# A change to a kernel

A Trainium2 kernel in raw Bass. Each change is traced through the code before it is run; then its result is given, and at the end why.

## The inputs

From the reference program:

~~~python
kernel_name = 'mk_flamingo_gated_d2_seqx_r8_1b9f37'
~~~

The reference program's inputs, by name, type and shape:

~~~text
x: float32 [16, 128, 256]
ctx_1024: float32 [16, 128, 128]
mask_BxS2_bf1: bool [16, 128]
g_xattn: float32 [2]
g_ffn: float32 [2]
L0_xattn_Wq: float32 [256, 2048]
L0_xattn_Wk: float32 [128, 2048]
L0_xattn_Wv: float32 [128, 2048]
L0_xattn_Wo: float32 [2048, 256]
L0_xattn_gq: float32 [128]
L0_xattn_gk: float32 [128]
L0_ffn_gate_W_packed: int32 [2048, 128]
L0_ffn_gate_scales: float32 [2048, 8]
L0_ffn_up_W_packed: int32 [2048, 128]
L0_ffn_up_scales: float32 [2048, 8]
L0_ffn_down_W_packed: int32 [256, 1024]
L0_ffn_down_scales: float32 [256, 64]
L1_xattn_Wq: float32 [256, 2048]
L1_xattn_Wk: float32 [128, 1024]
L1_xattn_Wv: float32 [128, 1024]
L1_xattn_Wo: float32 [2048, 256]
L1_ffn_W_router: float32 [8, 256]
L1_ffn_W_sgate: float32 [1, 256]
L1_ffn_Ws_gate_up: float32 [256, 1408]
L1_ffn_Ws_down: float32 [704, 256]
L1_ffn_We_gate_up: float32 [8, 256, 352]
L1_ffn_We_down: float32 [8, 176, 256]
~~~

## The kernel

This version passes the check below. Parts that the changes do not touch are left out, as marked.

~~~python
from contextlib import ExitStack
import concourse.bass as bass
from concourse import mybir
F32 = mybir.dt.float32
F32R = mybir.dt.float32r
I32 = mybir.dt.int32
U8 = mybir.dt.uint8
F8 = mybir.dt.float8e3
ALU = mybir.AluOpType
ACT = mybir.ActivationFunctionType
AX = mybir.AxisListType
P = 128
B = 16
D = 256
KD = D // P
H = 16
GB = 4
G = B // GB
N = GB * P
QH = 4
NQ = H // QH
EPS = 1e-5
MASKED = -float(2 ** 100)
SKV = 8
I_SH, I_MOE, E = 704, 176, 8
REST = I_SH % P
FULL = I_SH - REST
NF0 = 2048
def f32(ap):
    return ap.bitcast(F32)
class Core:
    def __init__(self, nc, ctx):
        self.nc, self.ctx = nc, ctx
        self.x = self.sb("x_sb", [P, B, D])
        self.ident = self.sb("ident", [P, P])
        self.gates = self.sb("gates", [P, 4])
        self.half = self.sb("half", [P, 16])
        self.bn, self.mv, self.rstd = self.sb("bn", [P, GB, 6]), self.sb("mv", [P, 7, GB]), self.sb("rstd", [P, GB])
        self.bank = [ctx.enter_context(nc.psum_tensor(f"bank{i}", [P, N], F32)) for i in range(8)]
        self.sems = []
        self.x_loaded = self.sem("x_loaded_first"), self.sem("x_loaded_rest")
    def sem(self, name):
        self.sems.append(self.nc.alloc_semaphore(name))
        return self.sems[-1]
    def recycle_semaphores(self, kept):
        self.nc.clear_and_free_semaphores([s for s in self.sems if s not in kept])
        self.sems = list(kept)
        self.nc.all_engine_barrier()
    def sb(self, name, shape, dt=F32):
        return self.ctx.enter_context(self.nc.sbuf_tensor(name, shape, dt))
    def two_views(self, name, shape, ctx):
        offset = (self.nc.sbuf_base + 31) // 32 * 32
        rounded = ctx.enter_context(self.nc.sbuf_tensor(f"{name}_lo", shape, F32R))
        return self.nc.alloc_sbuf_tensor_at(f"{name}_raw", shape, F32, offset=offset), rounded
def three_pass(nc, out, w, x, start, stop):
    nc.tensor.matmul(out, w[0], x[0], start=start, stop=False)
    nc.tensor.matmul(out, w[0], x[1], start=False, stop=False)
    return nc.tensor.matmul(out, w[1], x[0], start=False, stop=stop)
class TokenNorm:
    def __init__(self, nc, core, name, tiles=None):
        self.nc, self.core = nc, core
        self.bn, self.mv, self.rstd = tiles or (core.bn, core.mv, core.rstd)
        self.stats_ready, self.halves_ready, self.moments_ready, self.rstd_ready = self.sems = [
            core.sem(f"{n}_{name}") for n in ("stats_ready", "halves_ready", "moments_ready", "rstd_ready")]
    def statistics(self, dve, m):
        for b in range(GB):
            self.batch_statistics(m, b)
        self.moments(dve, m)
    def batch_statistics(self, m, b):
        self.nc.vector.bn_stats(self.bn[:, b, :], flat(self.core.x[:, bass.ds(m * GB + b, 1), :])).then_inc(self.stats_ready, 1)
# ... lines 71 to 83 left out
    def root(self, pool, m):
        pool.wait_ge(self.moments_ready, m + 1)
        self.nc.gpsimd.tensor_tensor(self.rstd[:, :], self.mv[:, 1, :], self.core.half[:, 0:GB], ALU.pow).then_inc(self.rstd_ready, 1)
    def normalise(self, dve, m, xn, ready):
        for b in range(GB):
            self.normalise_batch(dve, m, b, xn, ready)
    def normalise_batch(self, dve, m, b, xn, ready):
        if b == 0:
            dve.wait_ge(self.rstd_ready, m + 1)
        last = self.nc.vector.tensor_scalar(xn[:, b, :], flat(self.core.x[:, bass.ds(m * GB + b, 1), :]), self.mv[:, 0, b:b + 1],
                                            self.rstd[:, b:b + 1], ALU.subtract, ALU.mult)
        if b == GB - 1:
            last.then_inc(ready, 1)
def credit(name):
    return {"k_summed": 2, "pc_ready": 1, "out_read": 1}.get(name, 0)
def flat(ap):
    return ap.rearrange("p a b -> p (a b)")
class EarlyWeights:
    def __init__(self, nc, core, offset, a):
        def at(name, shape, first):
            return nc.alloc_sbuf_tensor_at(name, shape, F32, offset=offset + 4 * first)
        self.v, self.k, self.o = at("v_early", [P, SKV * P], 0), at("k_early", [P, SKV * P], SKV * P), at("o_early", [P, H, D], 2 * SKV * P)
        self.ctx = at("ctx_early", [P, B, P], 2 * SKV * P + H * D)
        self.loaded = {n: core.sem(f"{n}_early_loaded") for n in "vkoc"}
        self.a = a
    def load(self, sp):
        a = self.a
        sp.dma_start(self.v[:, :], a["L1_xattn_Wv"]).then_inc(self.loaded["v"], 16)
        sp.dma_start(self.k[:, :], a["L1_xattn_Wk"]).then_inc(self.loaded["k"], 16)
        sp.dma_start(self.ctx[:, :, :], a["ctx_1024"].rearrange("b s c -> s b c")).then_inc(self.loaded["c"], 16)
        sp.dma_start(self.o[:, :, :], a["L1_xattn_Wo"].rearrange("(h d) e -> d h e", d=P)).then_inc(self.loaded["o"], 16)
def prepare_attention(nc, core, layer, Wq, Wk, Wv, Wo, w, a, early, norm):
# ... lines 116 to 120 left out
    with ExitStack() as ctx:
        def sb(name, shape, dt=F32):
            return ctx.enter_context(nc.sbuf_tensor(f"{name}_p{layer}", shape, dt))
        def sem(name):
            return core.sem(f"{name}_p{layer}")
# ... lines 126 to 149 left out
        def is_product(n):
            return units[n][0] in ("vo", "m")
        def before(n):
            return sum(is_product(k) == is_product(n) for k in range(n))
# ... lines 154 to 177 left out
                def _(pool):
                    nc.gpsimd.memset(core.ident[:, :], 0.0).then_inc(zeroed, 1)
                    nc.gpsimd.memset(core.half[:, :], -0.5).then_inc(made, 1)
                    pool.wait_ge(zeroed, 1)
                    nc.gpsimd.affine_select(out=core.ident[:, :], in_=core.ident[:, :], compare_op=ALU.not_equal,
                                            fill=1.0, base=0, pattern=[[-1, P]], channel_multiplier=1).then_inc(ident_made, 1)
                    pool.wait_ge(made, 1)
                    pool.wait_ge(raw_hi, 2)
                    nc.gpsimd.tensor_tensor(w["q"][1][:, 1, :], q_raw[:, 1, :], f32(w["q"][0][:, 1, :]), ALU.subtract)
            else:
                @block.gpsimd
                def _(pool):
                    norm.root(pool, 0)
# ... lines 191 to 229 left out
            def target(kind, i, part):
                if kind == "vo":
                    return flat(w["vo"][part][:, 2 * i:2 * i + 2, :])
                return w["q"][part].rearrange("p k (h c) -> p h k c", c=P)[:, 2 * i:2 * i + 2, :, :]
            def bank_view(n, kind):
                return core.bank[n % 8][:, :].rearrange("p (h k c) -> p h k c", h=2, k=KD) if kind == "m" else core.bank[n % 8][:, :]
# ... lines 236 to 290 left out
    order = []
# ... lines 292 to 309 left out
    order = []
    def heads(names, i, k):
        group, j = divmod(k + i // GB - 1, NQ)
        if k + i // GB < G * NQ:
            order.extend((group, name, i % GB, j + 1) for name in names.split())
    def project(i, k):
        group, j = divmod(k - 1, NQ)
        if k < G * NQ:
            order.extend((group, name, i, j) for name in ("Q", "Qc"))
    def beside(words, g, routed):
        for word in words.split():
            name, i = word[:-1], int(word[-1])
            if name in ROUTE:
                if routed >= 0:
                    order.append((routed + 1, name, i, NQ - 1))
            elif name in NEXT:
                if g + 1 < G:
                    order.append((g, name, i, NQ - 1))
            elif g:
                order.append((g - 1, name, i, NQ))
# ... lines 330 to 366 left out
ROUTE = ("SR", "NA", "NM", "NB", "NX", "RT", "RL", "RS", "RQ", "RK", "PL", "SC")
NEXT = ("LNA", "LNB", "LA", "LM", "LB", "X", "CT", "CM", "CN")
PROJ = ("K", "Kc", "Kq", "Kr", "KN", "KH", "KT", "KTc", "Q", "Qc", "Qv", "Qq", "Qr", "Qp", "QT", "QTc")
RING = ("X", "CT", "K", "Q", "KT", "QT", "SR", "NX", "RT", "RK", "XF")
DRAINED = {"Kc": "K", "Qc": "Q", "Qv": "Q", "KTc": "KT", "QTc": "QT", "RL": "RT", "PL": "RK"}
def orders_of():
    def each(j, *names):
        return [(name, i, j) for i in range(4) for name in names]
# ... lines 375 to 391 left out
def attention(nc, core, layer, w, a, gate_up, norm, norm_after, packed, router):
    L = layer
    ctx_dram = a["ctx_1024"]
    with ExitStack() as ctx:
        def sb(name, shape, dt=F32):
            return ctx.enter_context(nc.sbuf_tensor(f"{name}_a{L}", shape, dt))
        def pair(name, shape):
            return [sb(f"{name}_{p}", shape, F32R) for p in ("hi", "lo")]
        sems = {}
        def sem(name):
            if name not in sems:
                sems[name] = core.sem(f"{name}_a{L}")
            return sems[name]
# ... lines 405 to 433 left out
        def out_of(b):
            return out_bank[b // 2][:, b % 2 * D:(b % 2 + 1) * D]
        def quads(g, j):
            return g * NQ + j
        def nth(per, m, i):
            return m * per + (i + 1)
        def round_of(name, g, j):
            if name in PROJ:
                return quads(g, j + 1)
            if name in NEXT:
                return g + 1
            if name in ROUTE:
                return max(g - 1, 0)
            if name == "E":
                return g
            return quads(g, j)
# ... lines 450 to 466 left out
        def walk(emit):
            if L == 0:
                for s in orders["start"]:
                    emit("start", -1, *s)
                with emit.engine.Fori(0, G - 1) as g:
                    for s in orders["body"]:
                        emit("body", g, *s)
                for s in orders["last"]:
                    emit("last", G - 1, *s)
            else:
                for g, *s in flat_order:
                    emit("flat", g, *s)
        def bank_of(part, g, name, i, j):
            fill = (DRAINED.get(name, name), i, j)
            if L == 0:
                return proj_bank[rings[part][1][fill]] if fill in rings[part][1] else None
            return proj_bank[flat_ring.index((g, *fill)) % 2] if (g, *fill) in flat_ring else None
# ... lines 484 to 486 left out
                def load(g):
                    src = ctx_dram[bass.ds(g * GB, GB)].rearrange("b s c -> s b c")
                    sp.dma_start(ctx_raw[:, :, :], src).then_inc(sem("ctx_loaded"), 16)
# ... lines 490 to 799 left out
def flamingo(nc, a, out):
    with ExitStack() as whole:
# ... lines 802 to 804 left out
        for layer in range(2):
# ... lines 806 to 809 left out
            else:
                whole.enter_context(nc.sbuf_tensor("router_space", [P, ROUTER_SPACE // 4], F32))
                router = Router(nc, core, a, shared_space)
            home = (nc.sbuf_base + 31) // 32 * 32
            with ExitStack() as ctx:
                def pair(name, shape):
                    return [ctx.enter_context(nc.sbuf_tensor(f"{name}_{p}{layer}", shape, F32R)) for p in ("hi", "lo")]
                def sb(name, shape, dt=F32):
                    return ctx.enter_context(nc.sbuf_tensor(f"{name}{layer}", shape, dt))
# ... lines 819 to 841 left out
class PackedWeights:
    BLOCK = 32
    CODE_BITS = 0xB8 - 256 << 24
    W = 3 * P
    def __init__(self, nc, core, a, offset):
        self.nc, self.a = nc, a
        def at(name, shape, dt=F32):
            tile = nc.alloc_sbuf_tensor_at(f"{name}_dq", shape, dt, offset=self.end)
            self.end += 4 * int(shape[1] if len(shape) == 2 else shape[1] * shape[2] * shape[3])
            return tile
        self.end = offset
        self.words = at("words", [P, NF0 // P, 3, P], I32)
        self.scale_raw = at("scale_raw", [P, 3 * P])
        self.scale = at("scale", [P, NF0 // P, 3, 8])
        self.loaded = core.sem("packed_loaded")
    def load(self, sp):
        a = self.a
        def rows(v):
            return v.rearrange("(t p) c -> p t c", p=P)
        for m, name in enumerate(("gate", "up")):
            sp.dma_start(self.words[:, :, m, :], rows(a[f"L0_ffn_{name}_W_packed"])).then_inc(self.loaded, 16)
            sp.dma_start(self.scale_raw[:, m * P:(m + 1) * P].rearrange("p (t c) -> p t c", c=8), rows(a[f"L0_ffn_{name}_scales"])).then_inc(self.loaded, 16)
        for e in range(KD):
            sp.dma_start(self.words[:, :, 2, e * (P // 2):(e + 1) * (P // 2)],
                         a["L0_ffn_down_W_packed"][e * P:(e + 1) * P].rearrange("p (t c) -> p t c", c=P // 2)).then_inc(self.loaded, 16)
        sp.dma_start(self.scale_raw[:, 2 * P:3 * P].rearrange("p (e c) -> p e c", e=KD),
                     a["L0_ffn_down_scales"].rearrange("(e p) c -> p e c", p=P)).then_inc(self.loaded, 16)
    LOADS = 7
# ... lines 870 to 873 left out
        def at(name, shape, *kinds):
            tiles = [nc.alloc_sbuf_tensor_at(f"{name}_{view}", shape, dt, offset=self.end) for view, dt in kinds]
            self.end += 4 * shape[1] * shape[2]
            return tiles
# ... lines 878 to 885 left out
    def load(self, dma, a):
        shared = a["L1_ffn_Ws_gate_up"].rearrange("(k c) n -> c k n", c=P)
        for half in range(2):
            dma.dma_start(self.ws_raw[:, :, half * FULL:(half + 1) * FULL], shared[:, :, half * I_SH:half * I_SH + FULL]).then_inc(self.loaded, 16)
            dma.dma_start(self.ws_raw[:, :, 2 * FULL + half * REST:2 * FULL + (half + 1) * REST],
                          shared[:, :, half * I_SH + FULL:(half + 1) * I_SH]).then_inc(self.loaded, 16)
        for k in range(KD):
            dma.dma_start(self.we_raw[:, k, :].rearrange("p (e n) -> p e n", e=E),
                          a["L1_ffn_We_gate_up"][:, k * P:(k + 1) * P, :].rearrange("e c n -> c e n")).then_inc(self.loaded, 16)
    def columns(self, i):
        return [slice(2 * FULL, 2 * I_SH)] if i == SLOTS - 1 else [slice(half * FULL + i * P, half * FULL + (i + 1) * P) for half in range(2)]
    def xt_of(self, part, k, m):
        return self.xt[part][:, m, k * N:(k + 1) * N]
    def transpose_tokens(self, m, k, bank):
        for b in range(GB):
            last = self.nc.tensor.transpose(bank[:, b * P:(b + 1) * P], self.router.pay[:, m * GB + b, k * P:(k + 1) * P], self.core.ident[:, :])
        last.then_inc(self.filled, 1)
    def tokens_hi(self, act, m, k, bank):
        act.wait_ge(self.filled, 2 * m + k + 1)
        self.nc.scalar.activation(self.xt_of(0, k, m), bank[:, :], ACT.Copy).then_inc(self.x_hi_ready, 1)
    def tokens_lo(self, dve, m, k, bank):
        dve.wait_ge(self.x_hi_ready, 2 * m + k + 1)
        self.nc.vector.tensor_tensor(self.xt_of(1, k, m), bank[:, :], f32(self.xt_of(0, k, m)), ALU.subtract).then_inc(self.released, 1)
    def weights_hi(self, act, i):
        if i == 0:
            act.wait_ge(self.loaded, 16 * 6)
        for cols in self.columns(i):
            self.nc.scalar.activation(self.ws[0][:, :, cols], self.ws_raw[:, :, cols], ACT.Copy).then_inc(self.ws_hi, 1)
    def weights_lo(self, dve, i):
        for half, cols in enumerate(self.columns(i)):
            dve.wait_ge(self.ws_hi, 2 * i + half + 1)
            last = self.nc.vector.tensor_tensor(self.ws[1][:, :, cols], self.ws_raw[:, :, cols], f32(self.ws[0][:, :, cols]), ALU.subtract)
        last.then_inc(self.ws_split, 1)
def feed_forward(nc, core, early, norm, packed):
    NT = NF0 // P
    LAG = 2
    with ExitStack() as ctx:
        def sb(name, shape, dt=F32):
            return ctx.enter_context(nc.sbuf_tensor(f"{name}_f0", shape, dt))
        def pair(name, shape):
            return [sb(f"{name}_{p}", shape, F32R) for p in ("hi", "lo")]
        sems = {}
        def sem(name):
            if name not in sems:
                sems[name] = core.sem(f"{name}_f0")
            return sems[name]
# ... lines 932 to 936 left out
        def xt_of(part, k, m):
            return xt[part][:, bass.ds((m * KD + k) * N, N)]
# ... lines 939 to 946 left out
        def out_of(b):
            return out_bank[b // 2][:, b % 2 * D:(b % 2 + 1) * D]
        ahead = {3: ["LNA 0"], 5: ["LNB 0"], 7: ["X 0", "X 1"]}
        late = {10: ["LNA 0"], 12: ["LNB 0"], 14: ["X 0", "X 1"]}
        def steps(*words, groups=0):
            return [(word.split()[0], int(word.split()[1]), groups) for word in words]
        def dequantised(i):
            return steps(*([f"CO {i + 4}"] if i + 4 < NT else []), *([f"VA {i + 3}"] if i + 3 < NT else []),
                         *([f"DG {i + 2}", f"DD {i + 2}"] if i + 2 < NT else []))
        def group_order(finish, prepare):
            rest = ["FLUSH 0"] + [f"D {i}" for i in range(NT - LAG, NT)]
            order = []
            for i in range(NT):
                order += steps(f"GU {i}") + (steps(*rest, groups=-1) if finish and i == 0 else [])
                order += steps("E 1", groups=-1) if finish and i == 1 else []
                order += steps(f"A {i}")
                order += steps("E 0", groups=-1) if finish and i == 0 else []
                order += [] if finish else dequantised(i)
                order += steps(f"D {i - LAG}") if i >= LAG else []
                order += steps(*(ahead if finish else late).get(i, []), groups=1) if prepare else []
            return order + (steps(*rest, "E 0", "E 1") if not prepare else [])
        start = steps("SC 0", "CO 0", "VA 0", "LNB 0", "CO 1", "VA 1", "X 0", "X 1", "DG 0", "DD 0", "CO 2", "DG 1", "DD 1", "VA 2", "CO 3") + group_order(False, True)
        orders = {"start": start, "body": group_order(True, True), "last": group_order(True, False)}
        per = {"X": 2, "DG": NT, "DD": NT}
# ... lines 971 to 973 left out
        for part, order in orders.items():
# ... lines 975 to 978 left out
        def nth(n, m, i):
            return m * n + (i + 1)
        def walk(emit):
            for s in orders["start"]:
                emit("start", 0, *s)
            with emit.engine.Fori(1, G - 1) as g:
                for s in orders["body"]:
                    emit("body", g, *s)
            for s in orders["last"]:
                emit("last", G - 1, *s)
        def wait_past(engine, semaphore, count):
            if not isinstance(count, int) or count > 0:
                engine.wait_ge(semaphore, count)
        with nc.Block() as block:
            @block.sync
            def _(sp):
                sp.wait_ge(sem("value_ready"), 2 * NT)
                early.load(sp)
            @block.tensor
            def _(pe):
                def bank_free(part, g, step):
                    ring, slots = rings[part]
                    k = ring.index(step)
                    if k >= 2 or part != "start":
                        before, gb = (ring, g) if k >= 2 else (rings["body"][0], g - 1)
                        n, i, groups = before[k - 2]
                        pe.wait_ge(released[n], nth(per[n], gb + groups, i))
                    return misc[slots[step]]
# ... lines 1007 to 1052 left out
                def split_hi(m, i):
                    act.wait_ge(sem("up_read"), m * NT + i + 1)
                    nc.scalar.activation(hs[0][:, i % (LAG + 1), :], hid[:, i % 2, :], ACT.Copy).then_inc(sem("h_hi_ready"), 1)
# ... lines 1056 to 1079 left out
                def split_lo(m, i):
                    dve.wait_ge(sem("h_hi_ready"), m * NT + i + 1)
                    s = i % (LAG + 1)
                    nc.vector.tensor_tensor(hs[1][:, s, :], hid[:, i % 2, :], f32(hs[0][:, s, :]), ALU.subtract).then_inc(sem("h_ready"), 1)
# ... lines 1084 to 1155 left out
REGION = 17 * P
TILES = (2 * B * P + E * (P - 1)) // P
PAY = D + 2
SLOTS = 6
DUP = 64
TAIL = I_MOE - P
STACK = DUP + TAIL
TOGETHER = 3
NF = E + 1
ROUTER_SPACE = 33792
class Router:
    def __init__(self, nc, core, a, offset):
        self.nc, self.core, self.a, self.end = nc, core, a, offset
        def at(name, shape, dt=F32):
            size = 4
            for n in shape[1:]:
                size *= n
            tile = nc.alloc_sbuf_tensor_at(f"{name}_r", shape, dt, offset=self.end)
            self.end += (size + 31) // 32 * 32
            return tile
        def sem(name):
            return core.sem(f"{name}_r")
        self.pay_space = offset
        self.pay = at("pay", [P, B, PAY])
        self.before, self.ones = at("before", [P, P], F32R), at("ones", [P, P], F32R)
# ... lines 1181 to 1198 left out
        self.rows_in = nc.dram_tensor("rows_in", (E * REGION, PAY), F32, kind="Internal").ap()
# ... lines 1200 to 1204 left out
        self.places_ready, self.rows_sent, self.router_step = sem("places_ready"), sem("rows_sent"), sem("router_step")
        self.steps = 0
    def load(self, sp):
        sp.dma_start(self.raw[0:1, :], self.a["L1_ffn_W_sgate"]).then_inc(self.loaded, 16)
        sp.dma_start(self.raw[1:NF, :], self.a["L1_ffn_W_router"]).then_inc(self.loaded, 16)
    def tensor_step(self, pe, name, m, i, bank):
        nc = self.nc
        if name == "SR":
            pe.wait_ge(self.loaded, 32)
            for k in range(KD):
                last = nc.tensor.transpose(bank[:, k * NF:(k + 1) * NF], self.raw[0:NF, k * P:(k + 1) * P], self.core.ident[0:NF, 0:NF])
        elif name == "NX":
            if i == 0:
                pe.wait_ge(self.normed, m + 1)
            for b in range(GB):
                last = nc.tensor.transpose(bank[:, b * P:(b + 1) * P], self.pay[:, m * GB + b, i * P:(i + 1) * P], self.core.ident[:, :])
        elif name == "RT":
            if m == 0:
                pe.wait_ge(self.released["SR"], 1)
            pe.wait_ge(self.released["NX"], 2 * m + 2)
            for b in range(GB):
                for k in range(KD):
                    last = nc.tensor.matmul(bank[:, b * 16:b * 16 + NF], self.tokens[:, k, b * P:(b + 1) * P], self.weights[:, k, :],
                                            start=k == 0, stop=k == KD - 1)
        elif name == "RK":
            if m == 0:
                pe.wait_ge(self.ones_made, 3)
            pe.wait_ge(self.member_ready, m + 1)
            member = self.member
            nc.tensor.matmul(bank[:, 0:GB * E], self.before[:, :], member[:, :], start=True, stop=False)
            for b in range(1, GB):
                nc.tensor.matmul(bank[:, b * E:GB * E], self.ones[:, :], member[:, 0:(GB - b) * E], start=False, stop=b == GB - 1)
            for b in range(GB):
                last = nc.tensor.matmul(bank[:, 64:64 + E], self.ones[:, :], member[:, b * E:(b + 1) * E], start=b == 0, stop=b == GB - 1)
        else:
            return
        last.then_inc(self.filled[name], 1)
    def scalar_step(self, act, name, m, i, bank):
        nc = self.nc
        if name == "SR":
            act.wait_ge(self.filled["SR"], 1)
            nc.scalar.activation(flat(self.weights[:, :, :]), bank[:, 0:KD * NF], ACT.Copy).then_inc(self.released["SR"], 1)
        elif name == "NX":
            act.wait_ge(self.filled["NX"], 2 * m + i + 1)
            if m and i == 0:
                act.wait_ge(self.filled["RT"], m)
            nc.scalar.activation(self.tokens[:, i, :], bank[:, :], ACT.Copy).then_inc(self.released["NX"], 1)
        elif name == "RL":
            act.wait_ge(self.shifted_ready, m + 1)
            nc.scalar.activation(flat(self.expd[:, :, :]), flat(self.shifted[:, :, :]), ACT.Exp).then_inc(self.exp_ready, 1)
    def chained(self, dve, ins):
        self.steps += 1
        ins.then_inc(self.router_step, 1)
        dve.wait_ge(self.router_step, self.steps)
    def vector_step(self, dve, name, m, i, bank):
        nc = self.nc
        logit, shifted, expd, sums, rsums = self.logit, self.shifted, self.expd, self.sums, self.rsums
        above, ties, rank, facts, chosen, picked = self.above, self.ties, self.rank, self.facts, self.chosen, self.picked
        own = slice(m * GB, (m + 1) * GB)
        if name == "NA":
            self.norm.batch_statistics(m, i)
        elif name == "NM":
            self.norm.moments(dve, m)
        elif name == "NB":
            self.norm.normalise_batch(dve, m, i, self.pay[:, own, 0:D], self.normed)
        elif name == "RL":
            dve.wait_ge(self.filled["RT"], m + 1)
            nc.vector.tensor_copy(logit[:, :, :], bank[:, 0:64].rearrange("p (b r) -> p b r", r=16)[:, :, 0:NF]).then_inc(self.released["RT"], 1)
            dve.wait_ge(self.released["RT"], m + 1)
            self.chained(dve, nc.vector.tensor_reduce(self.lmax[:, :], logit[:, :, 1:NF], AX.X, ALU.max))
            nc.vector.tensor_scalar(shifted[:, :, 0:1], logit[:, :, 0:1], -1.0, None, ALU.mult)
            nc.vector.tensor_tensor(shifted[:, :, 1:NF], logit[:, :, 1:NF], self.lmax[:, :].unsqueeze(2).to_broadcast([P, GB, E]),
                                    ALU.subtract).then_inc(self.shifted_ready, 1)
        elif name == "RS":
            dve.wait_ge(self.exp_ready, m + 1)
            nc.vector.tensor_reduce(sums[:, :, 0:1], expd[:, :, 1:NF], AX.X, ALU.add)
            self.chained(dve, nc.vector.tensor_scalar(sums[:, :, 1:2], expd[:, :, 0:1], 1.0, None, ALU.add))
            self.chained(dve, nc.vector.reciprocal(rsums[:, :, :], sums[:, :, :]))
            nc.vector.tensor_scalar(self.gate_s[:, own], rsums[:, :, 1:2].rearrange("p b r -> p (b r)"), self.core.gates[:, 3:4], None, ALU.mult)
            self.chained(dve, nc.vector.tensor_tensor(facts[:, 1, :, :], expd[:, :, 1:NF], rsums[:, :, 0:1].to_broadcast([P, GB, E]), ALU.mult))
        elif name == "RQ":
            prob = facts[:, 1, :, :]
            pj = prob.unsqueeze(2).to_broadcast([P, GB, E, E])
            pe_ = prob.unsqueeze(3).to_broadcast([P, GB, E, E])
            if i == 0:
                if m == 0:
                    dve.wait_ge(self.tri_made, 2)
                self.chained(dve, nc.vector.tensor_tensor(ties[:, :, :, :], pj, pe_, ALU.is_equal))
                nc.vector.tensor_tensor(above[:, :, :, :], pj, pe_, ALU.is_gt)
                self.chained(dve, nc.vector.tensor_tensor(ties[:, :, :, :], ties[:, :, :, :], self.tri[:, :, :].unsqueeze(1).to_broadcast([P, GB, E, E]), ALU.mult))
            else:
                self.chained(dve, nc.vector.tensor_tensor(above[:, :, :, :], above[:, :, :, :], ties[:, :, :, :], ALU.add))
                self.chained(dve, nc.vector.tensor_reduce(rank[:, :, :], above[:, :, :, :], AX.X, ALU.add))
                if m:
                    dve.wait_ge(self.filled["RK"], m)
                nc.vector.tensor_scalar(self.member[:, :], flat(rank[:, :, :]), 2.0, None, ALU.is_lt).then_inc(self.member_ready, 1)
                nc.vector.tensor_scalar(chosen[:, 0, :, :], rank[:, :, :], 0.0, None, ALU.is_equal)
                self.chained(dve, nc.vector.tensor_scalar(chosen[:, 1, :, :], rank[:, :, :], 1.0, None, ALU.is_equal))
        elif name == "PL" and i == 0:
            if m == 0:
                dve.wait_ge(self.counted, 6)
            dve.wait_ge(self.filled["RK"], m + 1)
            placed = bank[:, 0:GB * E].rearrange("p (b e) -> p b e", e=E)
            nc.vector.tensor_tensor(facts[:, 0, :, :], placed, self.base[:, m:m + 1, :].to_broadcast([P, GB, E]), ALU.add)
            nc.vector.tensor_tensor(self.base[:, m + 1, :], self.base[:, m, :], bank[:, 64:64 + E], ALU.add).then_inc(self.released["RK"], 1)
        elif name == "PL":
            dve.wait_ge(self.released["RK"], m + 1)
            prod = self.prod
            self.chained(dve, nc.vector.tensor_tensor(prod[:, :, :, :], chosen[:, :, :, :].rearrange("p r b e -> p r (b e)").unsqueeze(2).to_broadcast([P, 2, 3, GB * E]),
                                                      facts[:, :, :, :].rearrange("p q b e -> p q (b e)").unsqueeze(1).to_broadcast([P, 2, 3, GB * E]), ALU.mult))
            self.chained(dve, nc.vector.tensor_reduce(picked[:, :, :, :].rearrange("p r q b -> p (r q b)"),
                                                      prod[:, :, :, :].rearrange("p r q n -> p (r q n)").rearrange("p (x e) -> p x e", e=E), AX.X, ALU.add))
            nc.vector.tensor_copy(self.row_of[:, :, own], picked[:, :, 0, :])
            nc.vector.tensor_scalar(self.gate_w[:, :, own], picked[:, :, 1, :], self.core.gates[:, 3:4], None, ALU.mult)
            nc.vector.tensor_copy(self.pay[:, own, D + 1:D + 2], picked[:, 0, 2, :].unsqueeze(2)).then_inc(self.places_ready, 1)
    def scatter(self, row, where, out, done):
        self.nc.gpsimd.indirect_dma_start(out, bass.IndirectOffsetOnAxis(where, 0), row, None).then_inc(done, 16)
    def gpsimd_step(self, pool, name, m, i, bank):
        nc, before, tri, base = self.nc, self.before, self.tri, self.base
        if name == "SR":
            nc.gpsimd.memset(f32(self.ones[:, :]), 1.0).then_inc(self.ones_made, 1)
            nc.gpsimd.memset(f32(before[:, :]), 1.0).then_inc(self.ones_made, 1)
            nc.gpsimd.memset(tri[:, :, :], 1.0).then_inc(self.tri_made, 1)
            for tile, pattern, first, lanes in ((self.pay[:, :, D:D + 1], [[2 * P, B]], 0, 2), (self.facts[:, 2, :, :], [[0, GB], [1, E]], 0, 0),
                                                (base[:, 0, :], [[REGION, E]], 0, 0), (self.lane[:, :], [[0, 1]], 0, 1),
                                                (self.spill[:, :], [[P, 40]], 2 * B * P, 1), (self.number[:, :], [[1, 40]], 0, 0)):
                nc.gpsimd.iota(tile, pattern, base=first, channel_multiplier=lanes, allow_small_or_imprecise_dtypes=True).then_inc(self.counted, 1)
            pool.wait_ge(self.ones_made, 2)
            nc.gpsimd.affine_select(out=before[:, :], in_=f32(before[:, :]), compare_op=ALU.is_gt, fill=0.0, base=0,
                                    pattern=[[1, P]], channel_multiplier=-1).then_inc(self.ones_made, 1)
            pool.wait_ge(self.tri_made, 1)
            nc.gpsimd.affine_select(out=tri[:, :, :], in_=tri[:, :, :], compare_op=ALU.is_gt, fill=0.0, base=0,
                                    pattern=[[1, E], [-1, E]], channel_multiplier=0).then_inc(self.tri_made, 1)
        elif name == "NM":
            self.norm.root(pool, m)
        elif name == "SC":
            b = m * GB + i
            pool.wait_ge(self.places_ready, m + 1)
            for r in range(2):
                self.scatter(self.pay[:, b, :], self.row_of[:, r, b:b + 1], self.rows_in[:, :], self.rows_sent)
def routed_feed_forward(nc, core, a, out_dram, gate_up, router, home):
    sems = {}
    def sem(name):
        if name not in sems:
            sems[name] = core.sem(f"{name}_f1")
        return sems[name]
    def at(name, offset, shape, dt=F32):
        return nc.alloc_sbuf_tensor_at(f"{name}_f1", shape, dt, offset=offset)
    ws, we_raw, we_lo = gate_up.ws, gate_up.we_raw, gate_up.we_lo
    xt_space, xt_of = gate_up.xt_space, gate_up.xt_of
    we_hi = at("we_hi", home, [P, KD, E * 2 * I_MOE], F32R)
    ds_space = home + 4 * KD * E * 2 * I_MOE
    ds_raw, ds_lo = at("ds_raw", ds_space, [P, SLOTS, D]), at("ds_lo", ds_space, [P, SLOTS, D], F32R)
    hid = at("hid", ds_space + 4 * SLOTS * D, [P, 2, N])
    free = [gate_up.end]
    def behind(name, shape, dt=F32):
        size = 4
        for n in shape[1:]:
            size *= n
        free[0] += size
        return at(name, free[0] - size, shape, dt)
    we = [we_hi, we_lo]
    de_space = free[0]
    de_raw, de_lo = behind("de_raw", [P, 2, E, D]), at("de_lo", de_space, [P, 2, E, D], F32R)
    de = [behind("de_hi", [P, 2, E, D], F32R), de_lo]
    hs = [behind(f"hs_{n}", [P, 3, N], F32R) for n in ("hi", "lo")]
    act_space = free[0]
    act_g = behind("act_g", [P, 2, N])
    assert free[0] <= nc.sbuf_usable_end
    ds = [at("ds_hi", router.end, [P, SLOTS, D], F32R), ds_lo]
    expert_f, first, local, expert_i, row_i = [at(n, router.scratch + 160 * k, [P, 40], t) for k, (n, t) in enumerate(
        (("expert_f", F32), ("first", F32), ("local", F32), ("expert_i", I32), ("row_i", I32)))]
    past, pad_rows = at("past", router.scratch + 800, [P, 40, E]), at("pad_rows", router.scratch + 2080, [P, PAY])
    number, spill, goal, dest, base = router.number, router.spill, router.goal, router.dest, router.base
    lo_space = xt_space + 4 * G * KD * N
    xs_raw, y_sb = at("xs_raw", xt_space, [P, 3, PAY]), at("y_sb", xt_space + 4 * KD * N, [P, 3, D])
    e_act, e_hid = at("e_act", act_space, [P, 2, I_MOE]), at("e_hid", act_space + 2 * 4 * I_MOE, [P, 2, P + STACK])
    xs = [at(f"xs_{n}", lo_space + 2048 * k, [P, 2, KD * P], F32R) for k, n in enumerate(("hi", "lo"))]
    ht = [at(f"ht_{n}", lo_space + 4096 + 2048 * k, [P, 2, 2 * P], F32R) for k, n in enumerate(("hi", "lo"))]
    de_flat = [v[:, :, :, :].rearrange("p c e d -> p c (e d)") for v in de]
    y_tok = [at(f"y_tok{k}", space, [P, 2, GB, 2 * D]) for k, space in enumerate((router.pay_space, home))]
    y_tok = [y_tok[m // 2][:, m % 2, :, :] for m in range(G)]
    rows_out = nc.dram_tensor("rows_out", (2 * B * P + TILES * P, D), F32, kind="Internal").ap()
    by_token = rows_out[0:2 * B * P].rearrange("(b s r) d -> s b (r d)", s=P, r=2)
    out_bank, misc, g_bank, u_bank = core.bank[0:2], core.bank[2:4], core.bank[4:6], core.bank[6:8]
    AHEAD = 15
    LAST = G - 1
    def width(i):
        return min(P, I_SH - i * P)
    def out_of(b):
        return out_bank[b // 2][:, b % 2 * D:(b % 2 + 1) * D]
    extras = {
        0: ["NB 3 0", "NB 3 1", "NB 3 2", "NB 3 3", "SC 2 0", "SC 2 1", "SC 2 2", "SC 2 3"],
        1: ["NX 3 0", "NX 3 1", "SD 0", "SD 1", "SD 2"],
        2: ["X 1 0", "X 1 1", "RT 3", "SD 3", "SD 4", "SD 5"],
        3: ["RL 3", "SE 0", "SE 1"],
        4: ["RS 3", "RQ 3 0"],
        5: ["RQ 3 1"],
        6: ["RK 3", "SE 2", "SE 3"],
        7: ["PL 3 0", "PL 3 1", "SC 3 0", "SC 3 1", "SC 3 2", "SC 3 3", "SE 4"],
        8: ["TB 0"],
        9: ["X 2 0", "X 2 1", "SE 5"],
        10: ["X 3 0", "X 3 1", "SE 6"],
        11: ["SE 7"],
        12: ["SX 0", "SX 1", "SX 2"],
        13: ["SX 3", "SX 4", "SX 5"],
        14: ["SX 6", "SX 7"],
        18: ["CB 0 0"], 19: ["CB 0 1", "CB 1 0"], 20: ["CB 1 1"], 21: ["CB 2 0", "CB 2 1"], 22: ["CB 3 0"], 23: ["CB 3 1"],
    }
    def steps(*words):
        return [(w.split()[0], *(int(n) for n in w.split()[1:])) for w in words]
    def finish(m):
        return steps(f"FL {m}", f"D {m} 4", f"D {m} 5")
    def slot(s):
        m, i = divmod(s, SLOTS)
        out = steps(f"GU {s}")
        if i == 0 and s:
            out += finish(m - 1)
        if m and i == 1:
            out += steps(f"E {m - 1} 1")
        out += steps(f"A {s}")
        if i == 0 and s:
            out += steps(f"E {m - 1} 0")
        if i >= 2:
            out += steps(f"D {m} {i - 2}")
        return out + steps(*extras.get(s, []))
    order = steps("NA 3 0", "NA 3 1", "NA 3 2", "NA 3 3", "NM 3")
    for s in range(AHEAD):
        order += slot(s)
    order += steps("XT 0")
    for j in range(TILES + 1):
        order += steps(f"XT {j + 1}") if j + 1 < TILES else []
        order += steps(f"GE {j}") if j < TILES else []
        order += steps(f"HT {j - 1}") if j else []
        order += steps(f"DN {j - 2}") if j >= 2 else []
    order += slot(AHEAD)[:1] + steps(f"DN {TILES - 1}") + slot(AHEAD)[1:]
    for s in range(AHEAD + 1, G * SLOTS):
        order += slot(s)
    order += finish(LAST) + steps(f"E {LAST} 0", f"E {LAST} 1")
    filled = {"X": gate_up.filled, "XT": sem("xt_filled"), **router.filled}
    released = {"X": gate_up.released, "XT": sem("xt_released"), **router.released}
    ring = [s for s in order if s[0] in filled]
    def count(step):
        name, arg = step[0], step[1:]
        if name in ("X", "NX"):
            return 2 * arg[0] + arg[1] + 1
        return arg[0] + 1
    def bank_of(step):
        return misc[ring.index(step) % 2]
    def routing_bank(step):
        fill = {"RL": ("RT", *step[1:]), "PL": ("RK", step[1])}.get(step[0], step)
        return bank_of(fill) if fill in ring else None
    def routing(step):
        return step[0], step[1], step[2] if len(step) > 2 else 0, routing_bank(step)
    with nc.Block() as block:
        @block.sync
        def _(sp):
            full, tail = divmod(I_SH, P)
            shared = a["L1_ffn_Ws_down"]
            sp.dma_start(ds_raw[:, 0:full, :], shared[0:full * P].rearrange("(t p) d -> p t d", p=P)).then_inc(sem("ds_loaded"), 16)
            for lane in (0, DUP):
                sp.dma_start(ds_raw[lane:lane + tail, full, :], shared[full * P:I_SH]).then_inc(sem("ds_loaded"), 16)
            down = a["L1_ffn_We_down"].rearrange("e p d -> p e d")
            sp.wait_ge(sem("up_filled"), 4)
            sp.dma_start(de_raw[:, 0, :, :], down[0:P]).then_inc(sem("de_loaded"), 16)
            for lane, rows in ((0, TAIL), (TAIL, DUP - TAIL), (DUP, TAIL)):
                sp.dma_start(de_raw[lane:lane + rows, 1, :, :], down[P:P + rows]).then_inc(sem("de_loaded"), 16)
            sp.wait_ge(sem("table_ready"), 1)
            sp.wait_ge(sem("up_filled"), SLOTS)
            sp.wait_ge(router.rows_sent, 16 * (2 * B + E))
            for j in range(TILES):
                if j % TOGETHER == 0:
                    _, rows = nc.values_load_multi_w_load_instructions(
                        row_i[0:1, j:min(j + TOGETHER, TILES)], [mybir.EngineType.SP], min_val=0, max_val=E * REGION - P,
                        skip_runtime_bounds_check_because="the table holds rows of the experts' regions")
                row = rows[j % TOGETHER]
                if j >= 3:
                    sp.wait_ge(filled["XT"], j - 2)
                    sp.wait_ge(sem("dest_ready"), j - 2)
                sp.dma_start(xs_raw[:, j % 3, :], router.rows_in[bass.ds(row, P), :]).then_inc(sem(f"xs_loaded{j % 3}"), 16)
            for k in range(3):
                sp.wait_ge(sem(f"y_sent{k}"), 16 * len(range(k, TILES, 3)))
            sp.wait_ge(filled["X"], 2 * G)
            for m in range(G):
                if m == 2:
                    sp.wait_ge(sem("ge_filled"), TILES)
                sp.dma_start(y_tok[m], by_token[:, m * GB:(m + 1) * GB, :]).then_inc(sem(f"y_back{m}"), 16)
            def store(first, batches):
                sp.dma_start(out_dram[first:first + batches].rearrange("b s d -> s b d"), core.x[:, first:first + batches, :]).then_inc(sem("stored"), 16)
            for m in range(LAST):
                sp.wait_ge(sem("combined"), m + 1)
                store(m * GB, GB)
            for half in range(2):
                sp.wait_ge(sem("out_freed"), 2 * G - 1 + half)
                store(LAST * GB + 2 * half, 2)
            sp.wait_ge(sem("stored"), 16 * (G + 1))
        @block.tensor
        def _(pe):
            def ring_bank(step):
                k = ring.index(step)
                if k >= 2:
                    old = ring[k - 2]
                    pe.wait_ge(released[old[0]], count(old))
                return misc[k % 2]
            experts = []
            for step in order:
                name, arg = step[0], step[1:]
                bank = ring_bank(step) if step in ring else None
                if name in ROUTE:
                    router.tensor_step(pe, *routing(step))
                elif name == "X":
                    gate_up.transpose_tokens(*arg, bank)
                elif name == "GU":
                    s, = arg
                    m, i = divmod(s, SLOTS)
                    if i == 0:
                        pe.wait_ge(released["X"], 2 * m + 2)
                    if m == 0:
                        pe.wait_ge(gate_up.ws_split, i + 1)
                    if s in (AHEAD, AHEAD + 1):
                        pe.wait_ge(sem("e_hid_ready"), TILES)
                        pe.wait_ge(sem("ht_ready"), TILES)
                        pe.wait_ge(sem("y_ready"), TILES - 1 + s - AHEAD)
                    for half, (bank, cols) in enumerate(zip((g_bank[s % 2], u_bank[s % 2]), gate_up.columns(i))):
                        if s >= 2:
                            pe.wait_ge(sem("up_freed" if half or (s - 2) % SLOTS == SLOTS - 1 else "gate_freed"), s - 1)
                        for k in range(KD):
                            last = three_pass(nc, bank[:, :], [v[:, k, cols] for v in ws], [xt_of(p, k, m) for p in range(2)],
                                              k == 0, k == KD - 1)
                    last.then_inc(sem("up_filled"), 1)
                elif name == "D":
                    m, i = arg
                    s = m * SLOTS + i
                    pe.wait_ge(sem("h_ready"), s + 1)
                    if m == 0:
                        pe.wait_ge(sem("ds_split"), i + 1)
                    if i == 0 and m:
                        pe.wait_ge(sem("out_freed"), 2 * m)
                    for b in range(GB):
                        toks = slice(b * P, (b + 1) * P)
                        if i < SLOTS - 1:
                            last = three_pass(nc, out_of(b), [v[:, s % 3, toks] for v in hs], [v[:, i, :] for v in ds], i == 0 and b % 2 == 0, False)
                        else:
                            nc.tensor.matmul(out_of(b), hs[0][:, s % 3, toks], ds[0][:, i, :], start=False, stop=False)
                            last = nc.tensor.matmul(out_of(b), hs[0][:, s % 3, toks], ds[1][:, i, :], start=False, stop=b % 2 == 1)
                            if b == 1:
                                last.then_inc(sem("half_down"), 1)
                    last.then_inc(sem("down_done"), 1)
                elif name == "XT":
                    j, = arg
                    pe.wait_ge(sem(f"xs_loaded{j % 3}"), 16 * (j // 3 + 1))
                    for k in range(KD):
                        last = nc.tensor.transpose(bank[:, k * P:(k + 1) * P], xs_raw[:, j % 3, k * P:(k + 1) * P], core.ident[:, :])
                    last.then_inc(filled["XT"], 1)
                elif name == "GE":
                    j, = arg
                    if j % TOGETHER == 0:
                        if j == 0:
                            pe.wait_ge(sem("table_ready"), 1)
                        _, values = nc.values_load_multi_w_load_instructions(
                            expert_i[0:1, j:min(j + TOGETHER, TILES)], [mybir.EngineType.PE], min_val=0, max_val=E - 1,
                            skip_runtime_bounds_check_because="the table holds counts of experts, at most E - 1")
                        experts.extend(values)
                    pe.wait_ge(released["XT"], j + 1)
                    if j == 0:
                        pe.wait_ge(sem("we_split"), E)
                    if j < 2:
                        pe.wait_ge(sem("gate_freed"), AHEAD)
                        pe.wait_ge(sem("up_freed"), AHEAD)
                    else:
                        pe.wait_ge(sem("e_hid_ready"), j - 1)
                    for k in range(KD):
                        last = three_pass(nc, g_bank[j % 2][:, 0:2 * I_MOE], [v[:, j % 2, k * P:(k + 1) * P] for v in xs],
                                          [v[:, k, bass.ds(experts[j] * (2 * I_MOE), 2 * I_MOE)] for v in we], k == 0, k == KD - 1)
                    last.then_inc(sem("ge_filled"), 1)
                elif name == "HT":
                    j, = arg
                    pe.wait_ge(sem("e_hid_ready"), j + 1)
                    if j >= 2:
                        pe.wait_ge(sem("y_ready"), j - 1)
                    for c, rows in enumerate((P, STACK)):
                        last = nc.tensor.transpose(u_bank[j % 2][0:rows, c * P:(c + 1) * P], e_hid[:, j % 2, c * P:c * P + rows], core.ident[:, :])
                    last.then_inc(sem("ht_filled"), 1)
                elif name == "DN":
                    j, = arg
                    pe.wait_ge(sem("ht_ready"), j + 1)
                    if j == 0:
                        pe.wait_ge(sem("de_split"), E)
                    out, own = u_bank[j % 2][:, D:2 * D], bass.ds(experts[j] * D, D)
                    three_pass(nc, out, [v[:, j % 2, 0:P] for v in ht], [v[:, 0, own] for v in de_flat], True, False)
                    nc.tensor.matmul(out, ht[0][0:STACK, j % 2, P:2 * P], de_flat[0][0:STACK, 1, own], start=False, stop=False)
                    last = nc.tensor.matmul(out, ht[0][0:STACK, j % 2, P:2 * P], de_flat[1][0:STACK, 1, own], start=False, stop=True)
                    last.then_inc(sem("dn_filled"), 1)
        @block.scalar
        def _(act):
            def split_hi(s):
                r = width(s % SLOTS)
                act.wait_ge(sem("up_freed"), s + 1)
                nc.scalar.activation(hs[0][0:r, s % 3, :], hid[0:r, s % 2, :], ACT.Copy).then_inc(sem("h_hi_ready"), 1)
            for step in order:
                name, arg = step[0], step[1:]
                bank = bank_of(step) if step in ring else None
                if name in ROUTE:
                    router.scalar_step(act, *routing(step))
                elif name == "X":
                    gate_up.tokens_hi(act, *arg, bank)
                elif name == "SD":
                    i, = arg
                    if i == 0:
                        act.wait_ge(sem("ds_loaded"), 48)
                    nc.scalar.activation(ds[0][:, i, :], ds_raw[:, i, :], ACT.Copy).then_inc(sem("ds_hi"), 1)
                elif name == "SE":
                    e, = arg
                    cols = slice(e * 2 * I_MOE, (e + 1) * 2 * I_MOE)
                    nc.scalar.activation(we[0][:, :, cols], we_raw[:, :, cols], ACT.Copy).then_inc(sem("we_hi"), 1)
                elif name == "SX":
                    e, = arg
                    if e == 0:
                        act.wait_ge(sem("de_loaded"), 64)
                    part = (slice(0, STACK if e % 2 else P), e % 2, slice(e // 2 * 2, e // 2 * 2 + 2), slice(None))
                    nc.scalar.activation(de[0][part], de_raw[part], ACT.Copy).then_inc(sem("de_hi"), 1)
                elif name == "A":
                    s, = arg
                    r = width(s % SLOTS)
                    act.wait_ge(sem("up_filled"), s + 1)
                    nc.scalar.activation(act_g[0:r, s % 2, :], g_bank[s % 2][0:r, :], ACT.Silu).then_inc(sem("gate_freed"), 1)
                    if s % SLOTS:
                        split_hi(s - 1)
                elif name == "FL":
                    m, = arg
                    split_hi(m * SLOTS + SLOTS - 1)
                elif name == "XT":
                    j, = arg
                    act.wait_ge(filled["XT"], j + 1)
                    if j >= 2:
                        act.wait_ge(sem("ge_filled"), j - 1)
# ... lines 1641 to 1660 left out
        def _(dve):
            def split_lo(s):
                r = width(s % SLOTS)
                dve.wait_ge(sem("h_hi_ready"), s + 1)
                lo = hs[1][:, s % 3, :] if r == P else hs[0][DUP:DUP + r, s % 3, :]
                nc.vector.tensor_tensor(lo, hid[0:r, s % 2, :], f32(hs[0][0:r, s % 3, :]), ALU.subtract).then_inc(sem("h_ready"), 1)
            def chained(ins):
                router.chained(dve, ins)
# ... lines 1669 to 1694 left out
            for step in order:
# ... lines 1696 to 1719 left out
                elif name == "SE":
# ... lines 1721 to 1723 left out
                    nc.vector.tensor_tensor(we[1][:, :, cols], we_raw[:, :, cols], f32(we[0][:, :, cols]), ALU.subtract).then_inc(sem("we_split"), 1)
                elif name == "SX":
                    e, = arg
                    part = (slice(0, STACK if e % 2 else P), e % 2, slice(e // 2 * 2, e // 2 * 2 + 2), slice(None))
# ... lines 1728 to 1802 left out
_INS = ["x", "ctx_1024", "mask_BxS2_bf1", "g_xattn", "g_ffn",
# ... lines 1804 to 1807 left out
def kernel(**inputs):
# ... lines 1809 to 1813 left out
    for name in _INS:
# ... lines 1815 to 1818 left out
        aps[name] = nc.dram_tensor(f"in_{name}", v.shape, mybir.dt.from_np(v.dtype), kind="ExternalInput").ap()
    out = nc.dram_tensor("out", (B, P, D), F32, kind="ExternalOutput").ap()
# ... lines 1821 to 1824 left out
~~~

## The check

Each version is built for the chip and then run in the instruction-level simulator with its race detector on. The run must end, and the outputs must be finite and agree with the reference within bounds. A version can fail by a data race, a semaphore race, a deadlock, NaN or inf, wrong values, a read of memory that it has not written, or a refusal by the build. The simulator fills memory that was never written with NaN and refuses most reads of bytes that still belong to an earlier tile.

## Change 1, to the kernel above

~~~diff
--- before.py
+++ after.py
@@ -1406,9 +1406,9 @@
         9: ["X 2 0", "X 2 1", "SE 5"],
         10: ["X 3 0", "X 3 1", "SE 6"],
         11: ["SE 7"],
-        12: ["SX 0", "SX 1", "SX 2"],
-        13: ["SX 3", "SX 4", "SX 5"],
-        14: ["SX 6", "SX 7"],
+        12: ["SX 0", "SX 1"],
+        13: ["SX 2", "SX 3"],
+        14: ["SX 4"],
         18: ["CB 0 0"], 19: ["CB 0 1", "CB 1 0"], 20: ["CB 1 1"], 21: ["CB 2 0", "CB 2 1"], 22: ["CB 3 0"], 23: ["CB 3 1"],
     }
     def steps(*words):
@@ -1437,6 +1437,7 @@
         order += steps(f"GE {j}") if j < TILES else []
         order += steps(f"HT {j - 1}") if j else []
         order += steps(f"DN {j - 2}") if j >= 2 else []
+        order += steps(*(("SX 5", "SX 6"), ("SX 7",))[j]) if j < 2 else []
     order += slot(AHEAD)[:1] + steps(f"DN {TILES - 1}") + slot(AHEAD)[1:]
     for s in range(AHEAD + 1, G * SLOTS):
         order += slot(s)
~~~

### Trace

1. The hunks, in order.
 - Hunk 1: slots 12 to 14 of `extras` now hold SX 0-1, SX 2-3 and SX 4, where they held three, three and two steps.
 - Hunk 2: in the tile loop, SX 5 and SX 6 are appended at j=0 and SX 7 at j=1, after the DN term. The buffers touched are `de_raw`, `de_lo` (same bytes) and `de_hi`; the semaphores are `de_loaded`, `de_hi` and `de_split`. No bank, shape or allocation changes.

2. Does the new expression build and keep every step? `(("SX 5", "SX 6"), ("SX 7",))[j]` is evaluated only when `j < 2`, because the conditional encloses it. `TILES` is (4096 + 8*127)//128 = 5112//128 = 39, so the loop runs j=0..39 and the index never leaves 0 and 1. SX 0..7 appear once each, ascending. Slots 12 to 14 are below `AHEAD` = 15, so all five early steps precede XT 0. Closed.

3. The new order near the seam is: XT 0, XT 1, GE 0, SX 5, SX 6, XT 2, GE 1, HT 0, SX 7, XT 3, GE 2, HT 1, DN 0. ScalarE and VectorE both walk `order`. TensorE has no SX branch and skips it. `ring` keeps only names in `filled`, and SX is not one, so the `misc` bank parity of every ring step is unchanged.

4. Does DN 0 still read finished weights? TensorE holds `pe.wait_ge(sem("de_split"), E)` at j=0, with E=8. SX 7 is the eighth split, and it stands before DN 0. Later DN steps follow on the same queue. `de_flat` is named only in DN among the printed lines, and GE reads `we`, not `de`. The wait for 8 closes early reading of both parts.

5. Does SX read loaded bytes? `if e == 0: act.wait_ge(sem("de_loaded"), 64)` remains in slot 12, ahead of all other SX steps. Four DMAs of 16 give 64. For odd e the rows are 0:112, loaded as 0:48, 48:64 and 64:112; for even e all 128. SX 5 covers c=1, experts 4-5; SX 6 covers c=0, experts 6-7; SX 7 covers c=1, experts 6-7. These regions are disjoint, so a VectorE in-place write for one e cannot hit the ScalarE read of another. The rest of the VectorE SX body is left out, but the change does not alter it, and the ScalarE increments of `de_hi` still come in ascending e.

6. Can the late SX steps overwrite anything live in the tile phase? `de_raw` and `de_hi` come from `behind`, which advances `free[0]`, ahead of `hs` and `act_g`. `e_act` and `e_hid` sit at `act_space`: 1408 + 2*(128+112)*4 = 3328 bytes, within `act_g`'s 4096. `xs` and `ht` sit at `lo_space`, `xs_raw` and `y_sb` at `xt_space`, and `y_tok` at `router.pay_space` and `home`. None is carved from the `de` range. Closed by the bump in `behind`.

7. Can the moved steps make a cycle? ScalarE reaches SX 5 after XT 0, XT 1 and GE 0. Its XT 2 waits for `ge_filled` 1, from TensorE GE 0, which needs `we_split` 8 (SE 7, slot 11) and `released["XT"]`, not `de_split`. SX 7 on ScalarE follows HT 0, which needs TensorE's HT 0; that waits for `e_hid_ready` 1, from GE 0. TensorE XT 3, GE 2 and HT 1 need XT 1 released, XT 2 released and `e_hid_ready` 2, all from steps before SX 7 in `order`. The SP load of tile 3 needs `filled["XT"]` 1 and `dest_ready` 1; the latter's producer is left out, but tile 3 was already needed before DN 0. Only DN 0 waits for SX 7, and no printed step ahead of SX 7 needs DN 0. No cycle is found.

8. Do the neighbours lose an ordering? SX uses its own semaphores, so the counts of `xt_released`, `e_hid_ready` and `ht_ready` keep their step order. `router.chained` numbers its steps in VectorE emission order, and the SX line shown does not enter that count. At slot 15 TensorE still waits for `e_hid_ready`, `ht_ready` and `y_ready`, which protect the reused banks and `act_g`. Nothing there relied on an early SX.

9. Weighing: the riskiest access is TensorE's first `de_flat` read at DN 0, now only a few steps after SX 7. It is closed by `pe.wait_ge(sem("de_split"), E)`, with SX 7 ahead of DN 0's consumers on both producer queues. The left-out VectorE branches are a small remaining uncertainty. The forecast is a pass.

Verdict before the run: it passes the check (chance of passing: 93 in 100).

### Result

The version passed the check.

## Why change 1 passed

A near version deadlocked:

~~~text
DeadlockException: Deadlock detected!
simulate(): machine quiescent with 11 timeline(s) still parked — deadlock:
  Core 0: PE waits for DVE, DVE waits for ACT, ACT waits for PE.
  The program has branches, so an instruction said to be still to come may never run.
  Core 0: PE is stuck at I-16688 (FusedRegOps, just before kernel.py:56): de_split_f1 (Sem208) is 7 and must be >= 8. DVE I-15714 (TensorTensor, kernel.py:1730) would add 1, but DVE is stuck at it.
  Core 0: DVE is stuck at I-15714 (TensorTensor, kernel.py:1730): de_hi_f1 (Sem214) is 7 and must be >= 8. ACT I-14962 (Activation, kernel.py:1626) would add 1, but comes 1 instruction after I-14961, where ACT is stuck.
[cut]
~~~

From that version to this one:

~~~diff
--- before.py
+++ after.py
@@ -1438,5 +1438,5 @@
         order += steps(f"HT {j - 1}") if j else []
         order += steps(f"DN {j - 2}") if j >= 2 else []
-        order += steps(f"SX {j + 5}") if j < 3 else []
+        order += steps(*(("SX 5", "SX 6"), ("SX 7",))[j]) if j < 2 else []
     order += slot(AHEAD)[:1] + steps(f"DN {TILES - 1}") + slot(AHEAD)[1:]
     for s in range(AHEAD + 1, G * SLOTS):
~~~

The riskiest point is the place of SX 7, the eighth `de_split` increment, relative to DN 0. TensorE at DN 0 holds `pe.wait_ge(sem("de_split"), E)` with E = 8. ScalarE and VectorE walk the same `order`, so SX 7 must stand before any step in which either engine waits for DN 0.

The new line gives SX 5 and SX 6 at j=0 and SX 7 at j=1. DN 0 is appended only at j=2, by `steps(f"DN {j - 2}")`, so all eight splits precede it. The wait also keeps `de_flat` from being read early.

The near version placed `SX {j + 5}` at j=0, 1 and 2, so SX 7 came after DN 0. Its message shows PE with `de_split_f1` at 7 of 8, DVE at I-15714 with `de_hi_f1` at 7 of 8, and the needed ACT I-14962 one instruction behind I-14961, where ACT waits for PE. I-14961 is likely ScalarE's own part of DN 0; that branch is left out. The deciding rule, that a queue cannot issue the split its peer needs from behind a wait on what that peer does only after that split, comes from the code and the message.

On a chip. No chip run of this version is shown, and a pass in the simulator leaves that open.

The trace in hindsight. The forecast was right. Step 4 decided it, with the order written out in step 3 and the cycle test in step 7: "it stands before DN 0" is what the near version lacks. Recounted: 39 tiles and 40 loop trips, four DMAs for 64, rows up to 112, and 3328 of 4096 bytes. Step 5 (VectorE SX body), step 6 (where `xt_space` and `gate_up.end` lie), step 7 (ScalarE's HT branch, the `dest_ready` producer) and step 8 rested partly on left-out lines. The pass settles, for the simulator, the `dest_ready` doubt and the unseen VectorE branches.

To carry over. When producer steps are moved later in an order that several engines walk, check that the last increment a consumer's wait counts still precedes every step in which a producer engine waits for that consumer.
